# A change to a kernel

A Trainium2 kernel in raw Bass. Each change is traced through the code before it is run; then its result is given, and at the end why.

## The inputs

The reference program's inputs, by name, type and shape:

~~~text
dense_ctx: float32 [512, 16]
ids: int32 [512, 39]
tbl_0: float32 [12500, 32]
tbl_1: float32 [125000, 32]
tbl_2: float32 [1000, 32]
tbl_3: float32 [12500, 32]
tbl_4: float32 [12500, 32]
tbl_5: float32 [125000, 32]
tbl_6: float32 [1000, 32]
tbl_7: float32 [1250, 32]
tbl_8: float32 [125000, 32]
tbl_9: float32 [1000, 32]
tbl_10: float32 [1250, 32]
tbl_11: float32 [125000, 32]
tbl_12: float32 [12500, 32]
tbl_13: float32 [125000, 32]
tbl_14: float32 [12500, 32]
tbl_15: float32 [1000, 32]
tbl_16: float32 [1250, 32]
tbl_17: float32 [125000, 32]
tbl_18: float32 [1000, 32]
tbl_19: float32 [12500, 32]
tbl_20: float32 [1250, 32]
tbl_21: float32 [12500, 32]
tbl_22: float32 [1250, 32]
tbl_23: float32 [1000, 32]
tbl_24: float32 [1000, 32]
tbl_25: float32 [1000, 32]
tbl_26: float32 [12500, 32]
tbl_27: float32 [1000, 32]
tbl_28: float32 [12500, 32]
tbl_29: float32 [12500, 32]
tbl_30: float32 [1000, 32]
tbl_31: float32 [1000, 32]
tbl_32: float32 [12500, 32]
tbl_33: float32 [1250, 32]
tbl_34: float32 [1250, 32]
tbl_35: float32 [12500, 32]
tbl_36: float32 [12500, 32]
tbl_37: float32 [1000, 32]
tbl_38: float32 [12500, 32]
W_top1: float32 [757, 512]
b_top1: float32 [512]
W_top2: float32 [512, 256]
b_top2: float32 [256]
W_top3: float32 [256, 1]
L0_rec_w: float32 [32, 741, 32]
~~~

## The kernel

This version passes the check below.

~~~python
from contextlib import ExitStack
import numpy as np
import concourse.bass as bass
from concourse import mybir
ALU = mybir.AluOpType
ACT = mybir.ActivationFunctionType
BF16 = mybir.dt.bfloat16
F16 = mybir.dt.float16
F32 = mybir.dt.float32
I32 = mybir.dt.int32
P = 128
F = 39
K = 32
B = 512
NCHUNK = B // P
G = P // K
NBLK = -(-F // G)
NDENSE = 16
H1, H2 = 512, 256
M1, M2 = H1 // P, H2 // P
TABLE_ROWS = [12500, 125000, 1000, 12500, 12500, 125000, 1000, 1250, 125000, 1000, 1250, 125000, 12500,
              125000, 12500, 1000, 1250, 125000, 1000, 12500, 1250, 12500, 1250, 1000, 1000, 1000, 12500,
              1000, 12500, 12500, 1000, 1000, 12500, 1250, 1250, 12500, 12500, 1000, 12500]
HP = 125
LOOKED = [0, 1, 2, 4]
GATHERED = [J for J in range(NBLK) if J not in LOOKED]
NHOT = len(LOOKED)
SMALL = [f for f in range(F) if TABLE_ROWS[f] == 1000] + [f for f in range(F) if TABLE_ROWS[f] == 1250]
HOT_FIELDS = [SMALL[G * h:G * h + G] for h in range(NHOT)]
NSLICE = [TABLE_ROWS[fields[0]] // HP for fields in HOT_FIELDS]
assert all(TABLE_ROWS[f] == HP * n for fields, n in zip(HOT_FIELDS, NSLICE) for f in fields)
SLICE_BASE = [sum(NSLICE[:h]) for h in range(NHOT)]
ROW_SETS = sorted(set(NSLICE))
HOT_BUFS = 4
_rest = [f for f in range(F) if not any(f in fields for fields in HOT_FIELDS)]
BLOCKS = []
for _J in range(NBLK):
    if _J in LOOKED:
        BLOCKS.append(HOT_FIELDS[LOOKED.index(_J)])
    else:
        BLOCKS.append(_rest[:G])
        _rest = _rest[G:]
assert not _rest
FIELDS_IN = [len(fields) for fields in BLOCKS]
DIAGONAL = [[(2, 0), (0, 1), (1, 2), (1, 3)], [(3, 0), (3, 2)]]
QUADS = []
for _J in range(NBLK):
    QUADS += [(_J, _I, FIELDS_IN[_J]) for _I in range(_J)]
    QUADS.append((_J, _J, 2 if FIELDS_IN[_J] == G else 1))
NQUAD = len(QUADS)
TILE_BASE = [sum(n for _, _, n in QUADS[:q]) for q in range(NQUAD + 1)]
NTILE = TILE_BASE[-1]
FIRST_QUAD = [min(q for q in range(NQUAD) if QUADS[q][0] == J) for J in range(NBLK)]
LAST_QUAD = [max(q for q in range(NQUAD) if QUADS[q][0] == J) for J in range(NBLK)]
W_BASE = [sum(J + 2 for J in range(_J)) for _J in range(NBLK + 1)]
WTILES = W_BASE[NBLK]
PAIRS = [(q, i, min(2, QUADS[q][2] - i)) for q in range(NQUAD) for i in range(0, QUADS[q][2], 2)]
NPAIR = len(PAIRS)
PAIR_OF_TILE = [p for p, (_, _, n) in enumerate(PAIRS) for _ in range(n)]
FIRST_TILE = [TILE_BASE[q] + i for q, i, _ in PAIRS]
PAIRS_THROUGH = [sum(1 for p in PAIRS if p[0] <= q) for q in range(NQUAD)]
TSLOTS = 3
XSLOTS = 6
ZTILES = P // G
ZM = ZTILES // G
NZ = -(-NTILE // ZTILES)
ROUNDS = [[0, 1], [2, 3], [4]]
SEL_LAG = 2
KEEP_LEAD = 3
PACE = 2
Z_LAG = 2
PAUSE = 256
POOL_RESTS = {3: (3, 0), 4: (3, 1)}
def sources(q):
    J, I, n = QUADS[q]
    if I < J:
        return [[(r, c) for c in range(G)] for r in range(n)]
    if FIELDS_IN[J] == G:
        return DIAGONAL
    return [[pair for pair in DIAGONAL[0] if pair[1] < FIELDS_IN[J]]]
def w_tile(q, i):
    J, I, _ = QUADS[q]
    return W_BASE[J] + I + (i if I == J else 0)
def pair_of(a, b):
    i, j = min(a, b), max(a, b)
    return i * (2 * F - i - 1) // 2 + (j - i - 1)
def z_row(t, r):
    return (t // ZTILES) * P + (t % G) * K + (t % ZTILES // G) * G + r
_taken = {(TILE_BASE[q] + i, c) for q in range(NQUAD) for i, tile in enumerate(sources(q)) for _, c in tile}
_free = [[z_row(t, c) for c in range(G) if (t, c) not in _taken] for t in range(NTILE)]
DENSE_ROWS = [(rows[0], rows[1] - rows[0]) for rows in _free if len(rows) == 2][:NDENSE // 2]
assert len(DENSE_ROWS) == NDENSE // 2
DENSE_BLOCKS = sorted({first // P for first, _ in DENSE_ROWS})
def plan():
    steps, done = [], 0
    early = [(m, n) for n in range(len(ROUNDS)) for m in range(M1)]
    since = 0
    def sums(upto, exact):
        nonlocal done
        end = TILE_BASE[upto + 1] if upto >= 0 else 0
        while done < end and (exact or end - done >= G - done % G):
            n = min(G - done % G, end - done)
            steps.append(("sums", done, n))
            done += n
            if done % ZTILES == 0 or done == NTILE:
                steps.append(("z", (done - 1) // ZTILES, sum(s[0] == "sums" for s in steps)))
    def there(zb):
        names = [s[:2] for s in steps]
        return ("z", zb) in names and sum(s[0] == "quad" for s in names[names.index(("z", zb)):]) > Z_LAG
    steps += [("ids", 0), ("split", 0, 0), ("rest", 0, 0), ("look", 0, 0, 2), ("split", 0, 1), ("rest", 0, 1),
              ("ids", 1), ("split", 1, 0), ("look", 0, 2, 5), ("rest", 1, 0), ("split", 1, 1), ("look", 0, 5, 8),
              ("ids", 2), ("keep", 0), ("rest", 1, 1), ("split", 2, 0), ("look", 1, 0, 4), ("rest", 2, 0),
              ("split", 2, 1), ("ids", 3), ("look", 1, 4, 8), ("keep", 1), ("rest", 2, 1), ("split", 3, 0),
              ("quad", 0), ("look", 2, 0, 4), ("quad", 1), ("look", 2, 4, 8), ("split", 3, 1), ("keep", 2), ("quad", 2)]
    sums(0, True)
    look = [("look", 3, c, c + 2) for c in range(0, NSLICE[3], 2)]
    for q in range(3, NQUAD):
        J = QUADS[q][0]
        steps.append(("quad", q))
        since += 1
        for T in GATHERED:
            if q == FIRST_QUAD[T] - KEEP_LEAD:
                steps.append(("keep", T))
        near = any(0 < FIRST_QUAD[T] - KEEP_LEAD - q <= 1 for T in GATHERED)
        if early and since >= PACE and not near and all(there(zb) for zb in ROUNDS[early[0][1]]):
            steps.append(("early", *early.pop(0)))
            since = 0
        sums(q - SEL_LAG, False)
        sums(q - SEL_LAG - 1, True)
        if look and q >= FIRST_QUAD[2] + 1:
            steps.append(look.pop(0))
            if not look:
                steps.append(("keep", 4))
    sums(NQUAD - 2, True)
    steps += [("early", *e) for e in early]
    sums(NQUAD - 1, True)
    pool = [("rest", *s) for s in POOL_RESTS.values()]
    return [s for s in steps if s not in pool]
PLAN = plan()
SPLITS = [s[1:] for s in PLAN if s[0] == "split"]
TURNS = [s[1] for s in PLAN if s[0] == "keep"]
SUMS = [s for s in PLAN if s[0] == "sums"]
EARLY = [s[1:] for s in PLAN if s[0] == "early"]
SUMS_THROUGH = [next(i + 1 for i, s in enumerate(SUMS) if s[1] + s[2] >= FIRST_TILE[p] + PAIRS[p][2])
                for p in range(NPAIR)]
assert sorted(TURNS) == list(range(NBLK))
assert [T for T in TURNS if T in LOOKED] == LOOKED
def turns(J):
    return TURNS.index(J) + 1
def lay_out_weights(w, W_top1):
    wst = np.zeros((G, K, WTILES, G, K), w.dtype)
    w1 = np.zeros((NZ * P, H1), W_top1.dtype)
    for q, (J, I, n) in enumerate(QUADS):
        for i, tile in enumerate(sources(q)):
            for src, c in tile:
                a, b = BLOCKS[J][src], BLOCKS[I][c]
                block = w[:, pair_of(a, b), :]
                wst[src, :, w_tile(q, i), c, :] = block if a > b else block.T
                w1[z_row(TILE_BASE[q] + i, c)] = W_top1[pair_of(a, b)]
    for i, (first, step) in enumerate(DENSE_ROWS):
        w1[first:first + step + 1:step] = W_top1[F * (F - 1) // 2 + 2 * i:][:2]
    return wst.reshape(P, WTILES * P), w1
def dlrm_tower(nc, tables, hot_tables, ids, hot_ids, dense_t, wst, w1, w2, columns, y):
    with ExitStack() as ctx:
        def sb(name, shape, dt=F32):
            return ctx.enter_context(nc.sbuf_tensor(name, shape, dt))
        def sem(name):
            return ctx.enter_context(nc.semaphore(name))
        ids_sb = sb("ids_sb", [P, NCHUNK * F], I32)
        ident = sb("ident", [P, P])
        sel = sb("sel", [P, ZM, K])
        gathered = {J: sb(f"gathered{J}", [P, NCHUNK, P]) for J in GATHERED}
        eT = sb("eT", [P, NBLK, B])
        w_sb = sb("w_sb", [P, WTILES, P])
        prod = sb("prod", [P, XSLOTS, 2, B])
        row_int = {n: sb(f"row_int{n}", [P, n], I32) for n in ROW_SETS}
        row_of = {n: sb(f"row_of{n}", [P, n]) for n in ROW_SETS}
        hot_ids_sb = sb("hot_ids_sb", [NHOT * G, B], I32)
        ids16 = sb("ids16", [NHOT * G, B], F16)
        spread = sb("spread", [NHOT * G, NHOT * G, HP], F16)
        ids_half = [sb(f"ids_half{h}", [P, G, B], F16) for h in range(NHOT)]
        tabs = sb("tabs", [P, G * K * sum(NSLICE)])
        tab = [tabs[:, G * K * SLICE_BASE[h]:G * K * (SLICE_BASE[h] + NSLICE[h])].rearrange("p (f c) -> p f c", f=G)
               for h in range(NHOT)]
        parts = [[sb(f"part{i}_{h}", [P, G, NSLICE[h] * K], BF16) for h in range(NHOT)] for i in range(3)]
        hot = [sb(f"hot{i}", [P, G, B], BF16) for i in range(HOT_BUFS)]
        columns_sb = sb("columns_sb", [P, M1 + 2 * M2])
        b1_sb = columns_sb[:, 0:M1]
        b2_sb = columns_sb[:, M1:M1 + M2]
        w3_sb = columns_sb[:, M1 + M2:]
        w1_sb = sb("w1_sb", [P, NZ, H1])
        w2_sb = sb("w2_sb", [P, M1, H2])
        z_sb = sb("z_sb", [P, NZ, B])
        h_early = [tabs[:, M1 * B * i:M1 * B * (i + 1)].rearrange("p (m b) -> p m b", m=M1) for i in range(2)]
        pause = sb("pause", [P, PAUSE])
        h1_sum = [prod[:, m // 2, m % 2, :] for m in range(M1)]
        h1_sb = [prod[:, 2 + m // 2, m % 2, :] for m in range(M1)]
        h2_sb = [prod[:, 4, m, :] for m in range(M2)]
        y_sb = prod[0:1, 5, 0, :]
        t_ps = ctx.enter_context(nc.psum_tensor("t_ps", [P, 2 * TSLOTS, B], F32))
        z_ps = ctx.enter_context(nc.psum_tensor("z_ps", [P, B], F32))
        side_ps = ctx.enter_context(nc.psum_tensor("side_ps", [P, B], F32))
        look_ps = [t_ps[:, 4, :], t_ps[:, 5, :], z_ps[:, :], side_ps[:, :]]
        h1_ps = [t_ps[:, bank, :] for bank in (1, 5, 2, 3)]
        h2_ps = [t_ps[:, bank, :] for bank in (0, 4)]
        y_ps = z_ps[0:1, :]
        ids_in = sem("ids_in")
        hot_ids_in = sem("hot_ids_in")
        tab_in = [sem(f"tab_in{h}") for h in range(NHOT)]
        w_in = [sem(f"w_in{J}") for J in range(NBLK)]
        mlp_in = sem("mlp_in")
        consts_zero = sem("consts_zero")
        consts_made = sem("consts_made")
        pad_zeroed = sem("pad_zeroed")
        rows_numbered = sem("rows_numbered")
        rows_made = sem("rows_made")
        ids16_made = sem("ids16_made")
        spread_made = sem("spread_made")
        ids_spread = sem("ids_spread")
        ids_half_made = sem("ids_half_made")
        part_made = sem("part_made")
        rest_made = [sem(f"rest_made{h}") for h in range(NHOT)]
        hot_made = sem("hot_made")
        hot_used = sem("hot_used")
        rows_in = {J: sem(f"rows_in{J}") for J in GATHERED}
        paused = sem("paused")
        turned = sem("turned")
        eT_made = sem("eT_made")
        t_made = sem("t_made")
        multiplied = sem("multiplied")
        summed = sem("summed")
        z_kept = sem("z_kept")
        dense_in = {zb: sem(f"dense_in{zb}") for zb in DENSE_BLOCKS}
        early_made = sem("early_made")
        early_kept = sem("early_kept")
        early_added = sem("early_added")
        h1_made = sem("h1_made")
        h1_added = sem("h1_added")
        h1_kept = sem("h1_kept")
        h2_made = sem("h2_made")
        h2_kept = sem("h2_kept")
        y_made = sem("y_made")
        y_kept = sem("y_kept")
        y_out = sem("y_out")
        mlp_loads = [(w1_sb[:, :, :], w1.rearrange("(k p) n -> p k n", p=P)),
                     (w2_sb[:, :, :], w2.rearrange("(k p) n -> p k n", p=P)),
                     (columns_sb[:, :], columns)]
        tab_pieces = [(0, 112), (112, HP)]
        hot_block = [(h, c) for h in range(NHOT) for c in range(NSLICE[h])]
        def table_rest(engine, h, i):
            engine.wait_ge(part_made, SPLITS.index((h, i)) + 1)
            if i == 1:
                engine.wait_ge(rest_made[h], 1)
            engine.tensor_tensor(parts[2][h][0:HP, :, :] if i else tab[h][0:HP, :, :], tab[h][0:HP, :, :],
                                 parts[i][h][0:HP, :, :], ALU.subtract).then_inc(rest_made[h], 1)
        def wait_z(engine, zb):
            engine.wait_ge(z_kept, zb + 1)
            if zb in DENSE_BLOCKS:
                engine.wait_ge(dense_in[zb], 16 * sum(first // P == zb for first, _ in DENSE_ROWS))
        block = ctx.enter_context(nc.Block())
        @block.sync
        def _(sp):
            def load_table(h):
                for a, b in tab_pieces:
                    sp.dma_start(tab[h][a:b, :, :].rearrange("p f c -> p (f c)"),
                                 hot_tables[h][a:b, :]).then_inc(tab_in[h], 16)
            def load_w(J):
                a, b = W_BASE[J], W_BASE[J + 1] if J < NBLK - 1 else W_BASE[J] + J + 1
                sp.dma_start(w_sb[:, a:b, :].rearrange("p t c -> p (t c)"),
                             wst[:, P * a:P * b]).then_inc(w_in[J], 16)
            sp.dma_start(ids_sb[:, :], ids).then_inc(ids_in, 16)
            sp.dma_start(hot_ids_sb[:, :], hot_ids).then_inc(hot_ids_in, 16)
            load_table(0)
            load_table(1)
            load_table(2)
            for J in range(3):
                load_w(J)
            load_table(3)
            for J in range(3, NBLK):
                load_w(J)
            for dst, src in mlp_loads:
                sp.dma_start(dst, src).then_inc(mlp_in, 16)
            for step in PLAN:
                if step[0] == "z" and step[1] in DENSE_BLOCKS:
                    sp.wait_ge(z_kept, step[1] + 1)
                    for i, (first, row_step) in enumerate(DENSE_ROWS):
                        if first // P == step[1]:
                            p = first % P
                            sp.dma_start(z_sb[p:p + row_step + 1:row_step, step[1], :],
                                         dense_t[2 * i:2 * i + 2, :]).then_inc(dense_in[step[1]], 16)
            sp.wait_ge(y_kept, 1)
            sp.dma_start(y.rearrange("b o -> o b"), y_sb).then_inc(y_out, 16)
            sp.wait_ge(y_out, 16)
        @block.gpsimd
        def _(pool):
            pool.memset(ident[:, :], 0.0).then_inc(consts_zero, 1)
            pool.memset(sel[:, :, :], 1.0).then_inc(consts_zero, 1)
            for n in ROW_SETS:
                pool.iota(row_int[n][:, :], pattern=[[1, n]], base=0, channel_multiplier=n).then_inc(rows_numbered, 1)
            pool.wait_ge(consts_zero, 2)
            pool.affine_select(out=ident[:, :], in_=ident[:, :], compare_op=ALU.not_equal, fill=1.0, base=0,
                               pattern=[[-1, P]], channel_multiplier=1).then_inc(consts_made, 1)
            pool.affine_select(out=sel[:, :, :], in_=sel[:, :, :], compare_op=ALU.is_ge, fill=0.0, base=0,
                               pattern=[[P, ZM], [-K, K]], channel_multiplier=1).then_inc(consts_made, 1)
            pool.wait_ge(consts_made, 2)
            pool.affine_select(out=sel[:, :, :], in_=sel[:, :, :], compare_op=ALU.is_ge, fill=0.0, base=K - 1,
                               pattern=[[-P, ZM], [K, K]], channel_multiplier=-1).then_inc(consts_made, 1)
            pool.wait_ge(ids_in, 16)
            fields = [(J, r) for J in GATHERED for r in range(FIELDS_IN[J])]
            pauses = 0
            for n, (J, r) in enumerate(fields):
                f = BLOCKS[J][r]
                for b in range(NCHUNK):
                    pool.indirect_dma_start(
                        gathered[J][:, b, K * r:K * r + K], None, tables[f],
                        bass.IndirectOffsetOnAxis(ap=ids_sb[:, F * b + f:F * b + f + 1], axis=0),
                    ).then_inc(rows_in[J], 16)
                    if n < len(fields) - 1 and not (n in POOL_RESTS and b == NCHUNK - 1):
                        if pauses:
                            pool.wait_ge(paused, pauses)
                        pool.memset(pause[:, :], 0.0).then_inc(paused, 1)
                        pauses += 1
                if n in POOL_RESTS:
                    table_rest(pool, *POOL_RESTS[n])
            for i, (m, n) in enumerate(EARLY):
                if n > 0:
                    pool.wait_ge(early_kept, i + 1)
                    if n > 1:
                        pool.wait_ge(early_added, i - 2 * M1 + 1)
                    pool.tensor_tensor(h_early[0][:, m, :], h_early[0][:, m, :], h_early[1][:, m, :],
                                       ALU.add).then_inc(early_added, 1)
        @block.scalar
        def _(act):
            act.wait_ge(hot_ids_in, 16)
            act.activation(ids16[:, :], hot_ids_sb[:, :], ACT.Copy).then_inc(ids16_made, 1)
            act.wait_ge(rows_numbered, len(ROW_SETS))
            for n in ROW_SETS:
                act.activation(row_of[n][:, :], row_int[n][:, :], ACT.Copy).then_inc(rows_made, 1)
            for step in PLAN:
                if step[0] == "ids":
                    h = step[1]
                    act.wait_ge(ids_spread, h + 1)
                    act.activation(ids_half[h][0:HP, :, :], t_ps[0:HP, 0:G, :], ACT.Copy).then_inc(ids_half_made, 1)
                elif step[0] == "split":
                    h, i = step[1:]
                    if i == 0:
                        act.wait_ge(tab_in[h], 16 * len(tab_pieces))
                    else:
                        act.wait_ge(rest_made[h], 1)
                    act.activation(parts[i][h][0:HP, :, :], tab[h][0:HP, :, :], ACT.Copy).then_inc(part_made, 1)
                elif step[0] == "keep":
                    J = step[1]
                    n = K * FIELDS_IN[J]
                    if J in LOOKED:
                        h = LOOKED.index(J)
                        act.wait_ge(hot_used, SLICE_BASE[h] + NSLICE[h])
                        act.activation(eT[:, J, :], look_ps[h], ACT.Copy).then_inc(eT_made, 1)
                    else:
                        act.wait_ge(turned, GATHERED.index(J) + 1)
                        act.activation(eT[0:n, J, :], side_ps[0:n, :], ACT.Copy).then_inc(eT_made, 1)
                elif step[0] == "z":
                    act.wait_ge(summed, step[2])
                    act.activation(z_sb[:, step[1], :], z_ps[:, :], ACT.Copy).then_inc(z_kept, 1)
                elif step[0] == "early":
                    m, n = step[1:]
                    i = EARLY.index((m, n))
                    act.wait_ge(early_made, i + 1)
                    if n == 0:
                        act.wait_ge(mlp_in, 16 * len(mlp_loads))
                        for h in range(NHOT):
                            act.wait_ge(rest_made[h], 2)
                        act.activation(h_early[0][:, m, :], side_ps[:, :], ACT.Identity,
                                       bias=b1_sb[:, m:m + 1]).then_inc(early_kept, 1)
                    else:
                        if n > 1:
                            act.wait_ge(early_added, i - 2 * M1 + 1)
                        act.activation(h_early[1][:, m, :], side_ps[:, :], ACT.Copy).then_inc(early_kept, 1)
            for m in range(M1):
                act.wait_ge(h1_added, m + 1)
                act.activation(h1_sb[m], h1_sum[m], ACT.Relu).then_inc(h1_kept, 1)
            for m in range(M2):
                act.wait_ge(h2_made, m + 1)
                act.activation(h2_sb[m], h2_ps[m], ACT.Relu, bias=b2_sb[:, m:m + 1]).then_inc(h2_kept, 1)
            act.wait_ge(y_made, 1)
            act.activation(y_sb, y_ps, ACT.Copy).then_inc(y_kept, 1)
        @block.vector
        def _(dve):
            n = K * FIELDS_IN[NBLK - 1]
            dve.memset(eT[n:P, NBLK - 1, :], 0.0).then_inc(pad_zeroed, 1)
            dve.wait_ge(consts_made, 3)
            dve.tensor_copy(spread[:, :, :], ident[0:NHOT * G, 0:NHOT * G].rearrange("p (f o) -> p f o", o=1)
                            .broadcast_to([NHOT * G, NHOT * G, HP])).then_inc(spread_made, 1)
            for step in PLAN:
                if step[0] == "rest":
                    table_rest(dve, *step[1:])
                elif step[0] == "look":
                    h, c0, c1 = step[1:]
                    if c0 == 0:
                        dve.wait_ge(rows_made, len(ROW_SETS))
                        dve.wait_ge(ids_half_made, h + 1)
                    for c in range(c0, c1):
                        n = SLICE_BASE[h] + c
                        if n >= HOT_BUFS:
                            dve.wait_ge(hot_used, n - HOT_BUFS + 1)
                        dve.tensor_scalar(hot[n % HOT_BUFS][0:HP, :, :], ids_half[h][0:HP, :, :],
                                          row_of[NSLICE[h]][0:HP, c:c + 1], None, ALU.is_equal).then_inc(hot_made, 1)
                elif step[0] == "quad":
                    q = step[1]
                    J, I, _ = QUADS[q]
                    for p in range(NPAIR):
                        if PAIRS[p][0] != q:
                            continue
                        n = PAIRS[p][2]
                        dve.wait_ge(t_made, p + 1)
                        if q == FIRST_QUAD[J]:
                            dve.wait_ge(eT_made, turns(J))
                        if p >= XSLOTS:
                            dve.wait_ge(summed, SUMS_THROUGH[p - XSLOTS])
                        s = 2 * (p % TSLOTS)
                        dve.tensor_tensor(prod[:, p % XSLOTS, 0:n, :], t_ps[:, s:s + n, :],
                                          eT[:, I:I + 1, :].broadcast_to([P, n, B]), ALU.mult).then_inc(multiplied, 1)
            for m in range(M1):
                dve.wait_ge(h1_made, m + 1)
                if m == 0:
                    dve.wait_ge(early_kept, len(EARLY))
                    dve.wait_ge(early_added, M1 * (len(ROUNDS) - 1))
                    dve.wait_ge(summed, len(SUMS))
                dve.tensor_tensor(h1_sum[m], h1_ps[m], h_early[0][:, m, :], ALU.add).then_inc(h1_added, 1)
        @block.tensor
        def _(pe):
            side_used = []
            def side_free():
                while side_used:
                    pe.wait_ge(*side_used.pop())
            pe.wait_ge(consts_made, 3)
            pe.wait_ge(ids16_made, 1)
            pe.wait_ge(spread_made, 1)
            for step in PLAN:
                if step[0] == "ids":
                    h = step[1]
                    if h > 0:
                        pe.wait_ge(ids_half_made, h)
                    for r in range(G):
                        mm = pe.matmul(t_ps[0:HP, r, :], spread[:, G * h + r, :], ids16[:, :], start=True, stop=True)
                    mm.then_inc(ids_spread, 1)
                elif step[0] == "look":
                    h, c0, c1 = step[1:]
                    if c0 == 0:
                        pe.wait_ge(rest_made[h], 2)
                        if h == 3:
                            side_free()
                            side_used.append((eT_made, turns(LOOKED[h])))
                    for c in range(c0, c1):
                        n = SLICE_BASE[h] + c
                        pe.wait_ge(hot_made, n + 1)
                        for i in range(3):
                            for r in range(G):
                                mm = pe.matmul(look_ps[h][K * r:K * r + K, :],
                                               parts[i][h][0:HP, r, K * c:K * c + K],
                                               hot[n % HOT_BUFS][0:HP, r, :],
                                               start=(c == 0 and i == 0), stop=(c == NSLICE[h] - 1 and i == 2))
                        mm.then_inc(hot_used, 1)
                elif step[0] == "keep" and step[1] in GATHERED:
                    J = step[1]
                    n = K * FIELDS_IN[J]
                    pe.wait_ge(rows_in[J], 16 * FIELDS_IN[J] * NCHUNK)
                    side_free()
                    for b in range(NCHUNK):
                        mm = pe.transpose(side_ps[0:n, P * b:P * b + P], gathered[J][:, b, 0:n], ident[:, :])
                    mm.then_inc(turned, 1)
                    side_used.append((eT_made, turns(J)))
                elif step[0] == "quad":
                    q = step[1]
                    J, I, nt = QUADS[q]
                    if q == FIRST_QUAD[J]:
                        pe.wait_ge(eT_made, turns(J))
                        pe.wait_ge(w_in[J], 16)
                        if J == NBLK - 1:
                            pe.wait_ge(pad_zeroed, 1)
                    if q == 0:
                        pe.wait_ge(ids_half_made, NHOT)
                    if q == 1:
                        pe.wait_ge(eT_made, 2)
                    for p in range(NPAIR):
                        if PAIRS[p][0] != q:
                            continue
                        _, first, n = PAIRS[p]
                        if p >= TSLOTS:
                            pe.wait_ge(multiplied, p - TSLOTS + 1)
                        for i in range(first, first + n):
                            rows = slice(K * i, K * i + K) if I < J else slice(0, P)
                            mm = pe.matmul(t_ps[:, 2 * (p % TSLOTS) + i - first, :], w_sb[rows, w_tile(q, i), :],
                                           eT[rows, J, :], start=True, stop=True)
                        mm.then_inc(t_made, 1)
                elif step[0] == "sums":
                    for t in range(step[1], step[1] + step[2]):
                        p = PAIR_OF_TILE[t]
                        u = t % ZTILES
                        if t == step[1] or p != PAIR_OF_TILE[t - 1]:
                            pe.wait_ge(multiplied, p + 1)
                        if t == 0:
                            pe.wait_ge(eT_made, 3)
                        elif u == 0:
                            pe.wait_ge(z_kept, t // ZTILES)
                        mm = pe.matmul(z_ps[K * (u % G):K * (u % G) + K, :], sel[:, u // G, :],
                                       prod[:, p % XSLOTS, t - FIRST_TILE[p], :],
                                       start=(u < G), stop=(u >= ZTILES - G or t >= NTILE - G))
                    mm.then_inc(summed, 1)
                elif step[0] == "early":
                    m, n = step[1:]
                    side_free()
                    if n == 0:
                        pe.wait_ge(mlp_in, 16 * len(mlp_loads))
                    for zb in ROUNDS[n]:
                        wait_z(pe, zb)
                        mm = pe.matmul(side_ps[:, :], w1_sb[:, zb, P * m:P * m + P], z_sb[:, zb, :],
                                       start=(zb == ROUNDS[n][0]), stop=(zb == ROUNDS[n][-1]))
                    mm.then_inc(early_made, 1)
                    side_used.append((early_kept, EARLY.index((m, n)) + 1))
            for m in range(M1):
                if m == 0:
                    wait_z(pe, NZ - 1)
                    pe.wait_ge(multiplied, NPAIR)
                pe.matmul(h1_ps[m], w1_sb[:, NZ - 1, P * m:P * m + P], z_sb[:, NZ - 1, :],
                          start=True, stop=True).then_inc(h1_made, 1)
            for m in range(M2):
                for k in range(M1):
                    if m == 0:
                        pe.wait_ge(h1_kept, k + 1)
                    mm = pe.matmul(h2_ps[m], w2_sb[:, k, P * m:P * m + P], h1_sb[k],
                                   start=(k == 0), stop=(k == M1 - 1))
                mm.then_inc(h2_made, 1)
            for k in range(M2):
                pe.wait_ge(h2_kept, k + 1)
                mm = pe.matmul(y_ps, w3_sb[:, k:k + 1], h2_sb[k], start=(k == 0), stop=(k == M2 - 1))
            mm.then_inc(y_made, 1)
def kernel(**inputs):
    import concourse.bacc as bacc
    from concourse.bass_utils import run_bass_kernel_spmd
    a = {k: np.asarray(v) for k, v in inputs.items()}
    wst, w1 = lay_out_weights(a["L0_rec_w"], a["W_top1"])
    gathered_fields = [f for J in GATHERED for f in BLOCKS[J]]
    arrays = {f"tbl_{f}": np.ascontiguousarray(a[f"tbl_{f}"]) for f in gathered_fields}
    for h, fields in enumerate(HOT_FIELDS):
        arrays[f"hot_{h}"] = np.concatenate([a[f"tbl_{f}"].reshape(HP, -1) for f in fields], axis=1)
    arrays["ids"] = np.ascontiguousarray(a["ids"].reshape(NCHUNK, P, F).transpose(1, 0, 2).reshape(P, -1))
    arrays["hot_ids"] = np.ascontiguousarray(a["ids"].T[[f for fields in HOT_FIELDS for f in fields]])
    arrays["dense_t"] = np.ascontiguousarray(a["dense_ctx"].T)
    arrays["wst"], arrays["w1"] = wst, w1
    arrays["w2"] = np.ascontiguousarray(a["W_top2"])
    arrays["columns"] = np.concatenate(
        [a[n].reshape(-1, P).T for n in ("b_top1", "b_top2", "W_top3")], axis=1)
    nc = bacc.Bacc("TRN2", target_bir_lowering=False, num_devices=1)
    ap = {name: nc.dram_tensor(name, v.shape, mybir.dt.from_np(v.dtype), kind="ExternalInput").ap()
          for name, v in arrays.items()}
    y = nc.dram_tensor("y", (B, 1), F32, kind="ExternalOutput").ap()
    dlrm_tower(nc, {f: ap[f"tbl_{f}"] for f in gathered_fields}, [ap[f"hot_{h}"] for h in range(NHOT)],
               *(ap[n] for n in ("ids", "hot_ids", "dense_t", "wst", "w1", "w2", "columns")), y)
    r = run_bass_kernel_spmd(nc, [arrays], core_ids=[0])
    return r.results[0]["y"]
~~~

## The check

Each version is built for the chip and then run in the instruction-level simulator with its race detector on. The run must end, and the outputs must be finite and agree with the reference within bounds. A version can fail by a data race, a semaphore race, a deadlock, NaN or inf, wrong values, a read of memory that it has not written, or a refusal by the build. The simulator fills memory that was never written with NaN and refuses most reads of bytes that still belong to an earlier tile. The race detector takes semaphore waits and drains, with what follows from them, as order. Queue order serves between TensorE's matmuls and transposes, except in the row-tile case below; on another engine it does not order a compute instruction's write after an earlier compute instruction's read, whatever the distance. It also counts as data races, when nothing orders them, two engines on one PSUM bank and 32-partition quadrant, reads included; two matmuls from different row tiles of one tiling mode into one bank and quadrant; and two Pool instructions in which different Q7 cores both read or both write the same 16 partitions, the cores being counted from each operand's start partition. A wait on an engine's compute instruction covers its earlier compute instructions. Most reads of SBUF or PSUM bytes last written under another tensor's name are refused, padding included.

## Change 1, to the kernel above

~~~diff
--- before.py
+++ after.py
@@ -8,6 +8,8 @@
 F16 = mybir.dt.float16
 F32 = mybir.dt.float32
 I32 = mybir.dt.int32
+U16 = mybir.dt.uint16
+U8 = mybir.dt.uint8
 P = 128
 F = 39
 K = 32
@@ -31,7 +33,7 @@
 assert all(TABLE_ROWS[f] == HP * n for fields, n in zip(HOT_FIELDS, NSLICE) for f in fields)
 SLICE_BASE = [sum(NSLICE[:h]) for h in range(NHOT)]
 ROW_SETS = sorted(set(NSLICE))
-HOT_BUFS = 4
+HOT_BUFS = 6
 _rest = [f for f in range(F) if not any(f in fields for fields in HOT_FIELDS)]
 BLOCKS = []
 for _J in range(NBLK):
@@ -43,6 +45,7 @@
 assert not _rest
 FIELDS_IN = [len(fields) for fields in BLOCKS]
 DIAGONAL = [[(2, 0), (0, 1), (1, 2), (1, 3)], [(3, 0), (3, 2)]]
+DIAGONAL_PARTS = [[(0, 1, 2), (1, 2, G), (2, 0, 1)], [(3, 0, G)]]
 QUADS = []
 for _J in range(NBLK):
     QUADS += [(_J, _I, FIELDS_IN[_J]) for _I in range(_J)]
@@ -52,7 +55,7 @@
 NTILE = TILE_BASE[-1]
 FIRST_QUAD = [min(q for q in range(NQUAD) if QUADS[q][0] == J) for J in range(NBLK)]
 LAST_QUAD = [max(q for q in range(NQUAD) if QUADS[q][0] == J) for J in range(NBLK)]
-W_BASE = [sum(J + 2 for J in range(_J)) for _J in range(NBLK + 1)]
+W_BASE = [sum(J + 1 for J in range(_J)) for _J in range(NBLK + 1)]
 WTILES = W_BASE[NBLK]
 PAIRS = [(q, i, min(2, QUADS[q][2] - i)) for q in range(NQUAD) for i in range(0, QUADS[q][2], 2)]
 NPAIR = len(PAIRS)
@@ -70,7 +73,6 @@
 PACE = 2
 Z_LAG = 2
 PAUSE = 256
-POOL_RESTS = {3: (3, 0), 4: (3, 1)}
 def sources(q):
     J, I, n = QUADS[q]
     if I < J:
@@ -78,9 +80,9 @@
     if FIELDS_IN[J] == G:
         return DIAGONAL
     return [[pair for pair in DIAGONAL[0] if pair[1] < FIELDS_IN[J]]]
-def w_tile(q, i):
+def w_tile(q):
     J, I, _ = QUADS[q]
-    return W_BASE[J] + I + (i if I == J else 0)
+    return W_BASE[J] + I
 def pair_of(a, b):
     i, j = min(a, b), max(a, b)
     return i * (2 * F - i - 1) // 2 + (j - i - 1)
@@ -107,18 +109,16 @@
     def there(zb):
         names = [s[:2] for s in steps]
         return ("z", zb) in names and sum(s[0] == "quad" for s in names[names.index(("z", zb)):]) > Z_LAG
-    steps += [("ids", 0), ("split", 0, 0), ("rest", 0, 0), ("look", 0, 0, 2), ("split", 0, 1), ("rest", 0, 1),
-              ("ids", 1), ("split", 1, 0), ("look", 0, 2, 5), ("rest", 1, 0), ("split", 1, 1), ("look", 0, 5, 8),
-              ("ids", 2), ("keep", 0), ("rest", 1, 1), ("split", 2, 0), ("look", 1, 0, 4), ("rest", 2, 0),
-              ("split", 2, 1), ("ids", 3), ("look", 1, 4, 8), ("keep", 1), ("rest", 2, 1), ("split", 3, 0),
-              ("quad", 0), ("look", 2, 0, 4), ("quad", 1), ("look", 2, 4, 8), ("split", 3, 1), ("keep", 2), ("quad", 2)]
-    sums(0, True)
-    look = [("look", 3, c, c + 2) for c in range(0, NSLICE[3], 2)]
-    for q in range(3, NQUAD):
+    steps += [("ids", 0), ("lower", 0), ("look", 0, 0, 8), ("ids", 1), ("lower", 1), ("look", 1, 0, 8),
+              ("ids", 2), ("keep", 0), ("lower", 2), ("look", 2, 0, 8), ("ids", 3), ("keep", 1), ("lower", 3),
+              ("quad", 0), ("look", 3, 0, 2), ("keep", 2), ("quad", 1), ("look", 3, 2, 5), ("quad", 2),
+              ("look", 3, 5, 8), ("quad", 3), ("look", 3, 8, 10), ("keep", 4), ("keep", 3)]
+    sums(1, True)
+    for q in range(4, NQUAD):
         J = QUADS[q][0]
         steps.append(("quad", q))
         since += 1
-        for T in GATHERED:
+        for T in GATHERED[1:]:
             if q == FIRST_QUAD[T] - KEEP_LEAD:
                 steps.append(("keep", T))
         near = any(0 < FIRST_QUAD[T] - KEEP_LEAD - q <= 1 for T in GATHERED)
@@ -127,24 +127,18 @@
             since = 0
         sums(q - SEL_LAG, False)
         sums(q - SEL_LAG - 1, True)
-        if look and q >= FIRST_QUAD[2] + 1:
-            steps.append(look.pop(0))
-            if not look:
-                steps.append(("keep", 4))
     sums(NQUAD - 2, True)
     steps += [("early", *e) for e in early]
     sums(NQUAD - 1, True)
-    pool = [("rest", *s) for s in POOL_RESTS.values()]
-    return [s for s in steps if s not in pool]
+    return steps
 PLAN = plan()
-SPLITS = [s[1:] for s in PLAN if s[0] == "split"]
 TURNS = [s[1] for s in PLAN if s[0] == "keep"]
 SUMS = [s for s in PLAN if s[0] == "sums"]
 EARLY = [s[1:] for s in PLAN if s[0] == "early"]
 SUMS_THROUGH = [next(i + 1 for i, s in enumerate(SUMS) if s[1] + s[2] >= FIRST_TILE[p] + PAIRS[p][2])
                 for p in range(NPAIR)]
 assert sorted(TURNS) == list(range(NBLK))
-assert [T for T in TURNS if T in LOOKED] == LOOKED
+assert [T for T in TURNS if T in LOOKED] == LOOKED and [T for T in TURNS if T in GATHERED] == GATHERED
 def turns(J):
     return TURNS.index(J) + 1
 def lay_out_weights(w, W_top1):
@@ -155,7 +149,7 @@
             for src, c in tile:
                 a, b = BLOCKS[J][src], BLOCKS[I][c]
                 block = w[:, pair_of(a, b), :]
-                wst[src, :, w_tile(q, i), c, :] = block if a > b else block.T
+                wst[src, :, w_tile(q), c, :] = block if a > b else block.T
                 w1[z_row(TILE_BASE[q] + i, c)] = W_top1[pair_of(a, b)]
     for i, (first, step) in enumerate(DENSE_ROWS):
         w1[first:first + step + 1:step] = W_top1[F * (F - 1) // 2 + 2 * i:][:2]
@@ -182,7 +176,9 @@
         tabs = sb("tabs", [P, G * K * sum(NSLICE)])
         tab = [tabs[:, G * K * SLICE_BASE[h]:G * K * (SLICE_BASE[h] + NSLICE[h])].rearrange("p (f c) -> p f c", f=G)
                for h in range(NHOT)]
-        parts = [[sb(f"part{i}_{h}", [P, G, NSLICE[h] * K], BF16) for h in range(NHOT)] for i in range(3)]
+        upper = [tab[h].bitcast(BF16) for h in range(NHOT)]
+        bytes_of = [tab[h].bitcast(U8) for h in range(NHOT)]
+        lower = [[sb(f"lower{i}_{h}", [P, G, NSLICE[h] * K], BF16) for h in range(NHOT)] for i in range(2)]
         hot = [sb(f"hot{i}", [P, G, B], BF16) for i in range(HOT_BUFS)]
         columns_sb = sb("columns_sb", [P, M1 + 2 * M2])
         b1_sb = columns_sb[:, 0:M1]
@@ -197,12 +193,11 @@
         h1_sb = [prod[:, 2 + m // 2, m % 2, :] for m in range(M1)]
         h2_sb = [prod[:, 4, m, :] for m in range(M2)]
         y_sb = prod[0:1, 5, 0, :]
-        t_ps = ctx.enter_context(nc.psum_tensor("t_ps", [P, 2 * TSLOTS, B], F32))
-        z_ps = ctx.enter_context(nc.psum_tensor("z_ps", [P, B], F32))
-        side_ps = ctx.enter_context(nc.psum_tensor("side_ps", [P, B], F32))
-        look_ps = [t_ps[:, 4, :], t_ps[:, 5, :], z_ps[:, :], side_ps[:, :]]
-        h1_ps = [t_ps[:, bank, :] for bank in (1, 5, 2, 3)]
-        h2_ps = [t_ps[:, bank, :] for bank in (0, 4)]
+        ps = ctx.enter_context(nc.psum_tensor("ps", [P, 8, B], F32))
+        z_ps, side_ps = ps[:, 6, :], ps[:, 7, :]
+        look_ps = [[ps[:, bank, :] for bank in banks] for banks in [(4, 5), (6, 7), (4, 5), (6, 7)]]
+        h1_ps = [ps[:, bank, :] for bank in (1, 5, 2, 3)]
+        h2_ps = [ps[:, bank, :] for bank in (0, 4)]
         y_ps = z_ps[0:1, :]
         ids_in = sem("ids_in")
         hot_ids_in = sem("hot_ids_in")
@@ -218,8 +213,7 @@
         spread_made = sem("spread_made")
         ids_spread = sem("ids_spread")
         ids_half_made = sem("ids_half_made")
-        part_made = sem("part_made")
-        rest_made = [sem(f"rest_made{h}") for h in range(NHOT)]
+        lower_made = sem("lower_made")
         hot_made = sem("hot_made")
         hot_used = sem("hot_used")
         rows_in = {J: sem(f"rows_in{J}") for J in GATHERED}
@@ -247,12 +241,6 @@
                      (columns_sb[:, :], columns)]
         tab_pieces = [(0, 112), (112, HP)]
         hot_block = [(h, c) for h in range(NHOT) for c in range(NSLICE[h])]
-        def table_rest(engine, h, i):
-            engine.wait_ge(part_made, SPLITS.index((h, i)) + 1)
-            if i == 1:
-                engine.wait_ge(rest_made[h], 1)
-            engine.tensor_tensor(parts[2][h][0:HP, :, :] if i else tab[h][0:HP, :, :], tab[h][0:HP, :, :],
-                                 parts[i][h][0:HP, :, :], ALU.subtract).then_inc(rest_made[h], 1)
         def wait_z(engine, zb):
             engine.wait_ge(z_kept, zb + 1)
             if zb in DENSE_BLOCKS:
@@ -265,7 +253,7 @@
                     sp.dma_start(tab[h][a:b, :, :].rearrange("p f c -> p (f c)"),
                                  hot_tables[h][a:b, :]).then_inc(tab_in[h], 16)
             def load_w(J):
-                a, b = W_BASE[J], W_BASE[J + 1] if J < NBLK - 1 else W_BASE[J] + J + 1
+                a, b = W_BASE[J], W_BASE[J + 1]
                 sp.dma_start(w_sb[:, a:b, :].rearrange("p t c -> p (t c)"),
                              wst[:, P * a:P * b]).then_inc(w_in[J], 16)
             sp.dma_start(ids_sb[:, :], ids).then_inc(ids_in, 16)
@@ -315,13 +303,11 @@
                         gathered[J][:, b, K * r:K * r + K], None, tables[f],
                         bass.IndirectOffsetOnAxis(ap=ids_sb[:, F * b + f:F * b + f + 1], axis=0),
                     ).then_inc(rows_in[J], 16)
-                    if n < len(fields) - 1 and not (n in POOL_RESTS and b == NCHUNK - 1):
+                    if n < len(fields) - 1 or b < NCHUNK - 1:
                         if pauses:
                             pool.wait_ge(paused, pauses)
                         pool.memset(pause[:, :], 0.0).then_inc(paused, 1)
                         pauses += 1
-                if n in POOL_RESTS:
-                    table_rest(pool, *POOL_RESTS[n])
             for i, (m, n) in enumerate(EARLY):
                 if n > 0:
                     pool.wait_ge(early_kept, i + 1)
@@ -340,41 +326,42 @@
                 if step[0] == "ids":
                     h = step[1]
                     act.wait_ge(ids_spread, h + 1)
-                    act.activation(ids_half[h][0:HP, :, :], t_ps[0:HP, 0:G, :], ACT.Copy).then_inc(ids_half_made, 1)
-                elif step[0] == "split":
-                    h, i = step[1:]
-                    if i == 0:
-                        act.wait_ge(tab_in[h], 16 * len(tab_pieces))
-                    else:
-                        act.wait_ge(rest_made[h], 1)
-                    act.activation(parts[i][h][0:HP, :, :], tab[h][0:HP, :, :], ACT.Copy).then_inc(part_made, 1)
+                    act.activation(ids_half[h][0:HP, :, :], ps[0:HP, 0:G, :], ACT.Copy).then_inc(ids_half_made, 1)
+                elif step[0] == "lower":
+                    h = step[1]
+                    act.wait_ge(tab_in[h], 16 * len(tab_pieces))
+                    for i in range(2):
+                        act.activation(lower[i][h][0:HP, :, :], bytes_of[h][0:HP, :, 1 - i::4], ACT.Copy,
+                                       scale=256.0 if i == 0 else 1.0).then_inc(lower_made, 1)
                 elif step[0] == "keep":
                     J = step[1]
                     n = K * FIELDS_IN[J]
                     if J in LOOKED:
                         h = LOOKED.index(J)
                         act.wait_ge(hot_used, SLICE_BASE[h] + NSLICE[h])
-                        act.activation(eT[:, J, :], look_ps[h], ACT.Copy).then_inc(eT_made, 1)
+                        words = eT[:, J, :]
+                        act.activation(words.bitcast(BF16)[:, 1::2], look_ps[h][0], ACT.Copy)
+                        act.activation(words.bitcast(U16)[:, 0::2], look_ps[h][1], ACT.Copy).then_inc(eT_made, 1)
                     else:
                         act.wait_ge(turned, GATHERED.index(J) + 1)
                         act.activation(eT[0:n, J, :], side_ps[0:n, :], ACT.Copy).then_inc(eT_made, 1)
                 elif step[0] == "z":
                     act.wait_ge(summed, step[2])
-                    act.activation(z_sb[:, step[1], :], z_ps[:, :], ACT.Copy).then_inc(z_kept, 1)
+                    act.activation(z_sb[:, step[1], :], z_ps, ACT.Copy).then_inc(z_kept, 1)
                 elif step[0] == "early":
                     m, n = step[1:]
                     i = EARLY.index((m, n))
                     act.wait_ge(early_made, i + 1)
                     if n == 0:
                         act.wait_ge(mlp_in, 16 * len(mlp_loads))
-                        for h in range(NHOT):
-                            act.wait_ge(rest_made[h], 2)
-                        act.activation(h_early[0][:, m, :], side_ps[:, :], ACT.Identity,
+                        act.wait_ge(lower_made, 2 * NHOT)
+                        act.wait_ge(hot_used, len(hot_block))
+                        act.activation(h_early[0][:, m, :], side_ps, ACT.Identity,
                                        bias=b1_sb[:, m:m + 1]).then_inc(early_kept, 1)
                     else:
                         if n > 1:
                             act.wait_ge(early_added, i - 2 * M1 + 1)
-                        act.activation(h_early[1][:, m, :], side_ps[:, :], ACT.Copy).then_inc(early_kept, 1)
+                        act.activation(h_early[1][:, m, :], side_ps, ACT.Copy).then_inc(early_kept, 1)
             for m in range(M1):
                 act.wait_ge(h1_added, m + 1)
                 act.activation(h1_sb[m], h1_sum[m], ACT.Relu).then_inc(h1_kept, 1)
@@ -391,9 +378,7 @@
             dve.tensor_copy(spread[:, :, :], ident[0:NHOT * G, 0:NHOT * G].rearrange("p (f o) -> p f o", o=1)
                             .broadcast_to([NHOT * G, NHOT * G, HP])).then_inc(spread_made, 1)
             for step in PLAN:
-                if step[0] == "rest":
-                    table_rest(dve, *step[1:])
-                elif step[0] == "look":
+                if step[0] == "look":
                     h, c0, c1 = step[1:]
                     if c0 == 0:
                         dve.wait_ge(rows_made, len(ROW_SETS))
@@ -417,7 +402,7 @@
                         if p >= XSLOTS:
                             dve.wait_ge(summed, SUMS_THROUGH[p - XSLOTS])
                         s = 2 * (p % TSLOTS)
-                        dve.tensor_tensor(prod[:, p % XSLOTS, 0:n, :], t_ps[:, s:s + n, :],
+                        dve.tensor_tensor(prod[:, p % XSLOTS, 0:n, :], ps[:, s:s + n, :],
                                           eT[:, I:I + 1, :].broadcast_to([P, n, B]), ALU.mult).then_inc(multiplied, 1)
             for m in range(M1):
                 dve.wait_ge(h1_made, m + 1)
@@ -441,24 +426,29 @@
                     if h > 0:
                         pe.wait_ge(ids_half_made, h)
                     for r in range(G):
-                        mm = pe.matmul(t_ps[0:HP, r, :], spread[:, G * h + r, :], ids16[:, :], start=True, stop=True)
+                        mm = pe.matmul(ps[0:HP, r, :], spread[:, G * h + r, :], ids16[:, :], start=True, stop=True)
                     mm.then_inc(ids_spread, 1)
                 elif step[0] == "look":
                     h, c0, c1 = step[1:]
                     if c0 == 0:
-                        pe.wait_ge(rest_made[h], 2)
-                        if h == 3:
-                            side_free()
-                            side_used.append((eT_made, turns(LOOKED[h])))
+                        pe.wait_ge(tab_in[h], 16 * len(tab_pieces))
+                        pe.wait_ge(lower_made, 2 * (h + 1))
+                        if h >= 2:
+                            pe.wait_ge(eT_made, turns(LOOKED[h - 2]))
                     for c in range(c0, c1):
                         n = SLICE_BASE[h] + c
                         pe.wait_ge(hot_made, n + 1)
-                        for i in range(3):
+                        first, last = c == 0, c == NSLICE[h] - 1
+                        for r in range(G):
+                            pe.matmul(look_ps[h][0][K * r:K * r + K, :],
+                                      upper[h][0:HP, r, 2 * K * c + 1:2 * K * c + 2 * K:2],
+                                      hot[n % HOT_BUFS][0:HP, r, :], start=first, stop=last)
+                        for i in range(2):
                             for r in range(G):
-                                mm = pe.matmul(look_ps[h][K * r:K * r + K, :],
-                                               parts[i][h][0:HP, r, K * c:K * c + K],
+                                mm = pe.matmul(look_ps[h][1][K * r:K * r + K, :],
+                                               lower[i][h][0:HP, r, K * c:K * c + K],
                                                hot[n % HOT_BUFS][0:HP, r, :],
-                                               start=(c == 0 and i == 0), stop=(c == NSLICE[h] - 1 and i == 2))
+                                               start=(first and i == 0), stop=(last and i == 1))
                         mm.then_inc(hot_used, 1)
                 elif step[0] == "keep" and step[1] in GATHERED:
                     J = step[1]
@@ -480,7 +470,7 @@
                     if q == 0:
                         pe.wait_ge(ids_half_made, NHOT)
                     if q == 1:
-                        pe.wait_ge(eT_made, 2)
+                        pe.wait_ge(eT_made, turns(2))
                     for p in range(NPAIR):
                         if PAIRS[p][0] != q:
                             continue
@@ -488,9 +478,10 @@
                         if p >= TSLOTS:
                             pe.wait_ge(multiplied, p - TSLOTS + 1)
                         for i in range(first, first + n):
-                            rows = slice(K * i, K * i + K) if I < J else slice(0, P)
-                            mm = pe.matmul(t_ps[:, 2 * (p % TSLOTS) + i - first, :], w_sb[rows, w_tile(q, i), :],
-                                           eT[rows, J, :], start=True, stop=True)
+                            for src, c0, c1 in DIAGONAL_PARTS[i] if I == J else [(i, 0, G)]:
+                                rows, cols = slice(K * src, K * src + K), slice(K * c0, K * c1)
+                                mm = pe.matmul(ps[cols, 2 * (p % TSLOTS) + i - first, :], w_sb[rows, w_tile(q), cols],
+                                               eT[rows, J, :], start=True, stop=True)
                         mm.then_inc(t_made, 1)
                 elif step[0] == "sums":
                     for t in range(step[1], step[1] + step[2]):
@@ -499,7 +490,7 @@
                         if t == step[1] or p != PAIR_OF_TILE[t - 1]:
                             pe.wait_ge(multiplied, p + 1)
                         if t == 0:
-                            pe.wait_ge(eT_made, 3)
+                            pe.wait_ge(eT_made, turns(4))
                         elif u == 0:
                             pe.wait_ge(z_kept, t // ZTILES)
                         mm = pe.matmul(z_ps[K * (u % G):K * (u % G) + K, :], sel[:, u // G, :],
@@ -513,7 +504,7 @@
                         pe.wait_ge(mlp_in, 16 * len(mlp_loads))
                     for zb in ROUNDS[n]:
                         wait_z(pe, zb)
-                        mm = pe.matmul(side_ps[:, :], w1_sb[:, zb, P * m:P * m + P], z_sb[:, zb, :],
+                        mm = pe.matmul(side_ps, w1_sb[:, zb, P * m:P * m + P], z_sb[:, zb, :],
                                        start=(zb == ROUNDS[n][0]), stop=(zb == ROUNDS[n][-1]))
                     mm.then_inc(early_made, 1)
                     side_used.append((early_kept, EARLY.index((m, n)) + 1))
~~~

### Trace

1. The diff, hunk by hunk.
- Dtypes U16 and U8 are added.
- `HOT_BUFS` goes from 4 to 6.
- `DIAGONAL_PARTS` is added, `W_BASE` counts J+1 tiles per block, and `w_tile(q)` loses its `i`.
- `POOL_RESTS` goes, and Pool's pause condition changes.
- The plan head is rewritten: "lower" replaces "split"/"rest", all of look 3 now precedes quad 4, and keep 4 and then keep 3 close the head.
- `parts` becomes views `upper` and `bytes_of` of `tabs`, plus `lower` buffers.
- PSUM becomes one tensor `ps` with `z_ps` = bank 6 and `side_ps` = bank 7. `look_ps` gives two banks per block.
- `part_made` and `rest_made` give way to `lower_made`. The keep of a looked block becomes two ACT copies.
- PE look waits change, and the `side_free()` / `side_used.append` pair of h == 3 is removed.
- Diagonal quads run as 32-row parts. The waits at q == 1 and t == 0 use `turns`.

2. Constants. Twelve fields have 1000 rows, so NSLICE = [8, 8, 8, 10] and SLICE_BASE = [0, 8, 16, 24], 34 slices in all. GATHERED = [3, 5, 6, 7, 8, 9]. The keeps come in the order 0, 1, 2, 4, 3, ..., so turns(2) = 3, turns(4) = 4 and turns(3) = 5. Both TURNS asserts hold.

3. Space. `hot` gains 2·4·512·2 = 8192 bytes per partition. The parts fall from 3·8704 to 2·8704, and `w_sb` falls from 65 to 55 tiles, another 5120 bytes. The sum shrinks, and PSUM is exactly 8 banks.

4. Is the split arithmetic exact? In `upper`, indices 2Kc+1 to 2Kc+2K by 2 give 32 odd halfwords, the high halves of slice c. `bytes_of[..., 1 - i::4]` takes byte 1 times 256 and byte 0. Each has at most 8 significant bits, so BF16 holds it. Their PSUM sum is at most 65535, exact in fp32. The keep writes the high half as BF16 at `1::2` and the low half as U16 at `0::2`. Every byte of `eT[:, J, :]` is written under its own tensor name. The PSUM operands are only read in fp32 and the narrow writes go to SBUF, so the narrow-write rule of the Trainium skill's PSUM page is not touched. The values reassemble.

5. Does one increment cover both keep copies? Only the second has `.then_inc(eT_made, 1)`. A wait on it covers ACT's earlier instruction, and the two outputs share no byte.

6. Accumulation flags in look. At c = 0 the upper matmuls use start for each r, and every r is its own quadrant of one bank. The lower ones start only with i = 0. Each group is opened once, and all run with 125 rows, so no second row tile joins in.

7. Diagonal parts. Tile 0 uses src 0 to columns 32:64, src 1 to 64:128 and src 2 to 0:32. Tile 1 uses src 3 to 0:128. Could different row tiles meet in one bank and quadrant? In tile 0 the quadrants are 1, {2,3} and 0, all disjoint; tile 1 lies in the next bank. The weights of both tiles share one w tile, but the src rows {0,1,2} and {3} differ, and every other entry is zero. For J = 9 one tile remains, and src 1's column 3 is a zero block. All four quadrants are written, so DVE reads no stale part.

8. Banks 4 and 5: look 0, look 2, then quads. Look 2 waits `eT_made, turns(LOOKED[0])` = 1, which is keep 0. Quad 0 is pair 0, banks 0-1. Quad 1 is pairs 1 and 2, banks 2-5, after `pe.wait_ge(eT_made, turns(2))` = 3, keep 2. The ids copies read banks 0-3, and quad 0 waits `ids_half_made` 4. These banks are ordered.

9. Hot ring and progress. Slice n waits hot_used n-5 with six buffers: n = 6 waits 1, n = 33 waits 28. ACT runs ids 0, lower 0, ids 1, lower 1, ids 2, keep 0 (hot_used 8), lower 2, ids 3, keep 1 (16), lower 3, keep 2 (24), keep 4 (34). PE's look 3 needs lower_made 8 and eT_made 2, both given before keep 2. DVE's quad 0 precedes its look 3, as on PE. Product slots: pairs 0 to 5 fill before quad 4, whose pairs 6 and 7 need the sums of pairs 0 and 1, placed by `sums(1, True)` before it. No cycle shows.

10. Bank 6: look 1, look 3, then sums. Look 3 waits eT_made 2, keep 1. The first sum waits `eT_made, turns(4)` = 4, so keep 4's read of bank 6 is over.

11. Bank 7: look 1, look 3, then side use. `look_ps[3][1]` is bank 7, and `side_ps` is bank 7 too. Who orders the first transpose after keep 4's read? The plan has `("look", 3, 8, 10), ("keep", 4), ("keep", 3)`. On PE, keep 4 is not in GATHERED, so it does nothing. Keep 3 waits `rows_in[3]` ≥ 16·4·4 = 256, calls `side_free()`, then writes `side_ps[0:n, ...]`. The only appends to `side_used` left are in the gathered keep and in "early", and both come later. The list is therefore empty and `side_free()` emits no wait. On ACT, keep 4 waits hot_used 34 and then reads bank 6, then bank 7 by `act.activation(words.bitcast(U16)[:, 0::2], look_ps[h][1], ACT.Copy)`.

12. Could another wait carry that order? PE's last known eT_made is 3, from quad 1. The `rows_in[3]` increments come from Pool's DMAs, and before them Pool waits only consts, `ids_in` and `paused`. `hot_made` and `multiplied` come from DVE, which by quad 3 has waited eT_made 3 at most. `lower_made` 8 precedes keep 4 on ACT. Nothing orders keep 4's bank 7 read before the transposes. The wait for eT_made 4 at t == 0 comes after them in PE's stream. The pair is PE write against ACT read on one bank and all quadrants, with the same bytes. The Trainium skill's PSUM page calls such an overlap a collision, to be guarded by semaphore per bank and quadrant.

13. Reuse of `tabs` by `h_early`: ACT waits lower_made 8 and hot_used 34, so all PE reads of `upper` are done. The copy with n = 1 comes after those on ACT, whose waits persist. Pool reads after `early_kept`. This closes.

14. Weighing. Values, banks 0 to 6, the hot ring and the diagonal tiles hold up. Bank 7 between keep 4 and keep 3 has lost its wait with the removed `side_used.append`, and the detector should see the unordered pair on any schedule. Should the transposes land early, block 4's low halves would also be wrong, but the race is met first. The forecast is a data race on PSUM bank 7.

Verdict before the run: it fails with a data race (chance of passing: 4 in 100).

### Result

The version failed with a data race.

~~~text
PsumBankConflict: PSUM bank conflict (core 0): Activation READ(ps) and the earlier PE WRITE(ps) both use PSUM bank 7, partitions 0-31, and nothing orders them: the earlier instruction is PE instruction #444 and engine Activation is only synchronized with PE instructions through #440.
Prior Instruction I-1604 :  PE Matmult out=[dt.float32@ps_set+3968:[[4096, 128], [1, 128]]] in=[dt.float32@ident_set:[[128, 128], [1, 128]], dt.float32@gathered3_set+384:[[512, 128], [1, 128]]] start_tensor_calc=True stop_tensor_calc=True is_transpose=True tile_size=(128, 128) tile_position=(0, 0)  update:S[turned]++1
Current Instruction I-619 : ACT Activation out=[dt.uint16@eT_set+4096:[[10240, 128], [2, 512]]] in=[dt.float32@ps_set+3584:[[4096, 128], [1, 512]], 0, 1, 0] func=ActivationFunctionType.Copy  update:S[eT_made]++1
~~~

## Trying a fix

Steps 11 and 12 already found this: PE instruction #444, the transpose of `gathered3` that increments `turned`, and the Activation uint16 copy from `ps` both use bank 7 unordered. A repair must make keep 3 wait for keep 4; restoring the `side_used` entry at look 3 does so.

~~~diff
--- before.py
+++ after.py
@@ -436,4 +436,6 @@
                         if h >= 2:
                             pe.wait_ge(eT_made, turns(LOOKED[h - 2]))
+                        if h == 3:
+                            side_used.append((eT_made, turns(LOOKED[h])))
                     for c in range(c0, c1):
                         n = SLICE_BASE[h] + c
~~~

Keep 3's `side_free()` now waits for `eT_made` at 4, which ACT's second keep 4 copy raises after reading bank 7. Keep 4 needs only `hot_used` 34, given by look 3 earlier in PE's stream, so no cycle arises. No memory is added. The remaining risk is a second fault hidden behind this one, such as the byte views or the 32-row diagonal parts; the waits for product slots, banks and `tabs` recount cleanly. Chance of passing: 90 in 100.

The patched version passed the check.

The patched version passed, so the simulator finds this order enough and no second fault behind it; it was not run on a chip. The patch cures the fault. It gives up only the overlap of keep 3's transposes with keep 4's copies, which share bank 7, and it keeps the whole change. A direct `eT_made` wait in front of keep 3's transposes would serve as well.

## Why change 1 failed

The deciding rule is that two engines may not use one PSUM bank and quadrant without an order between them; it comes from the check. Before the change, the entry in `side_used` made the next side user wait for the looked block's keep. A chip would be at risk too: by the Trainium skill's PSUM page a simultaneous access is a hardware error with wrong read data, and a transpose landing first overwrites the low halves. No chip run is shown.

The trace in hindsight. The forecast of a data race was right, and steps 11 and 12 decided it. Recounted: 34 slices, 256 for `rows_in[3]`, turns(4) = 4 and turns(3) = 5, all as the trace has them. The patched version's pass, with only this wait added, settles for the simulator the doubts on the byte split, the diagonal parts, the hot ring of six and the reuse of `tabs`.

To carry over. When a change removes an entry from a list of pending waits, replay the list by hand to its next use, and check that the waits emitted there, or other waits, still order the other engines' earlier accesses to the shared PSUM bank and quadrants before it.
